# Second pass of the fused attention and int8 FFN kernel: four-deep output buffers and a new order of normalisation steps on the Scalar and Vector engines

A Trainium2 kernel in raw Bass, reviewed for correctness before it was run.

## The reference

~~~python
import numpy as np
import jax
import jax.numpy as jnp
def _softmax(x, axis=-1):
    return jax.nn.softmax(x, axis=axis)
def _gelu(x):
    return jax.nn.gelu(x, approximate=True)
def _silu(x):
    return jax.nn.silu(x)
def _sigmoid(x):
    return jax.nn.sigmoid(x)
def _layernorm(x, axis=-1, eps=1e-05):
    m = jnp.mean(x, axis=axis, keepdims=True)
    v = jnp.var(x, axis=axis, keepdims=True)
    return (x - m) / jnp.sqrt(v + eps)
def _scatter_add(tgt, idx, src, axis=0):
    return tgt.at[idx].add(src)
def _segment_sum(src, seg, n):
    return jax.ops.segment_sum(src, seg, n)
kernel_name = 'mk_seq_postln_d1_jaxref_r4_4725c7'
def setup_inputs(seed: int=0):
    np.random.seed(seed)
    _w = jnp.asarray
    def _L0_attn_setup():
        import jax, jax.numpy as jnp
        import numpy as np
        B, S, D, H = (4, 512, 256, 16)
        DH = D // H
        EPS = 1e-06
        def _phi(t):
            return jax.nn.elu(t) + 1.0
        key = jax.random.key(seed)
        ks = jax.random.split(key, 5)
        scale = 1.0 / np.sqrt(D)
        return {'x': jax.random.normal(ks[0], (B, S, D), dtype=jnp.float32), 'Wq': jax.random.normal(ks[1], (D, D), dtype=jnp.float32) * scale, 'Wk': jax.random.normal(ks[2], (D, D), dtype=jnp.float32) * scale, 'Wv': jax.random.normal(ks[3], (D, D), dtype=jnp.float32) * scale, 'Wo': jax.random.normal(ks[4], (D, D), dtype=jnp.float32) * scale}
    _L0_attn_in = _L0_attn_setup()
    def _L0_ffn_setup():
        import jax, jax.numpy as jnp
        import numpy as np
        EPS = 1e-05
        key = jax.random.key(seed)
        kx, kw, kb = jax.random.split(key, 3)
        B, S, K, N = (8, 2048, 256, 256)
        x = jax.random.normal(kx, (B, S, K), dtype=jnp.float32)
        W = jax.random.normal(kw, (N, K), dtype=jnp.float32) * 0.02
        weight_scale = jnp.maximum(jnp.max(jnp.abs(W), axis=1, keepdims=True) / 127.0, EPS)
        weight_int8 = jnp.clip(jnp.round(W / weight_scale), -128, 127).astype(jnp.int8)
        bias = jax.random.normal(kb, (N,), dtype=jnp.float32) * 0.01
        return {'x': x, 'weight_int8': weight_int8, 'weight_scale': weight_scale, 'bias': bias}
    _L0_ffn_in = _L0_ffn_setup()
    _d = {'L0_attn_x': _L0_attn_in['x'], 'L0_attn_Wq': _L0_attn_in['Wq'], 'L0_attn_Wk': _L0_attn_in['Wk'], 'L0_attn_Wv': _L0_attn_in['Wv'], 'L0_attn_Wo': _L0_attn_in['Wo'], 'L0_ffn_weight_int8': _L0_ffn_in['weight_int8'], 'L0_ffn_weight_scale': _L0_ffn_in['weight_scale'], 'L0_ffn_bias': _L0_ffn_in['bias']}
    _x0 = _d['L0_attn_x']
    _d['L0_attn_x'] = jax.random.normal(jax.random.fold_in(jax.random.key(seed), 1), (1, 4096, 256), dtype=_x0.dtype)
    del _x0
    return _d
def reference(L0_attn_x, L0_attn_Wq, L0_attn_Wk, L0_attn_Wv, L0_attn_Wo, L0_ffn_weight_int8, L0_ffn_weight_scale, L0_ffn_bias):
    def _L0_attn_ref(x, Wq, Wk, Wv, Wo):
        import jax, jax.numpy as jnp
        import numpy as np
        B, S, D, H = (4, 512, 256, 16)
        DH = D // H
        EPS = 1e-06
        def _phi(t):
            return jax.nn.elu(t) + 1.0
        b, s, d = x.shape
        q = _phi((x @ Wq).reshape(b, s, H, DH))
        k = _phi((x @ Wk).reshape(b, s, H, DH))
        v = (x @ Wv).reshape(b, s, H, DH)
        qT = jnp.moveaxis(q, 1, 0)
        kT = jnp.moveaxis(k, 1, 0)
        vT = jnp.moveaxis(v, 1, 0)
        S0 = jnp.zeros((b, H, DH, DH), dtype=x.dtype)
        z0 = jnp.zeros((b, H, DH), dtype=x.dtype)
        def step(carry, qkv):
            Smat, z = carry
            qt, kt, vt = qkv
            Smat = Smat + kt[..., :, None] * vt[..., None, :]
            z = z + kt
            num = jnp.einsum('bhd,bhde->bhe', qt, Smat)
            den = jnp.einsum('bhd,bhd->bh', qt, z)
            out = num / (den[..., None] + EPS)
            return ((Smat, z), out)
        _, outs = jax.lax.scan(step, (S0, z0), (qT, kT, vT))
        out = jnp.moveaxis(outs, 0, 1).reshape(b, s, d)
        return out @ Wo
    def _L0_ffn_ref(x, weight_int8, weight_scale, bias):
        import jax, jax.numpy as jnp
        import numpy as np
        EPS = 1e-05
        B, S, K = x.shape
        x2 = x.reshape(-1, K)
        x_scale = jnp.maximum(jnp.abs(x2).max() / 127.0, EPS)
        x_int8 = jnp.clip(jnp.round(x2 / x_scale), -128, 127).astype(jnp.int8)
        acc_i32 = jax.lax.dot_general(x_int8, weight_int8.T, dimension_numbers=(((1,), (0,)), ((), ())), preferred_element_type=jnp.int32)
        out = acc_i32.astype(jnp.float32) * x_scale * weight_scale.T
        out = out + bias
        return out.reshape(B, S, -1)
    x = L0_attn_x
    x = _layernorm(x + _L0_attn_ref(x, L0_attn_Wq, L0_attn_Wk, L0_attn_Wv, L0_attn_Wo), axis=-1)
    x = _layernorm(x + _L0_ffn_ref(x, L0_ffn_weight_int8, L0_ffn_weight_scale, L0_ffn_bias), axis=-1)
    return x
_drawn_inputs = setup_inputs
def setup_inputs(seed=0):
    import zlib
    import numpy as np
    out = dict(_drawn_inputs(seed))
    spreads = {}
    factors = {'L0_attn_Wq': 6.543, 'L0_attn_Wk': 3.508, 'L0_ffn_bias': 5.853}
    for name, (base, spread) in spreads.items():
        noise = np.random.default_rng([zlib.crc32(name.encode()), seed]).standard_normal(out[name].shape)
        drawn = base * np.exp(spread * noise) if base else spread * noise
        out[name] = jnp.asarray(drawn.astype(out[name].dtype))
    for name, factor in factors.items():
        out[name] = (out[name] * factor).astype(out[name].dtype)
    return out
~~~

## The kernel before

This version passed the check below.

~~~python
import concourse.bass as bass
from concourse import mybir
from contextlib import ExitStack
def linear_attention_int8_ffn_kernel(nc, x, xT, wq, wk, wv, wo, w8T, w_scale, bias, out):
    fp32, fp32r, bf16, int8 = (mybir.dt.float32, mybir.dt.float32r, mybir.dt.bfloat16, mybir.dt.int8)
    ALU = mybir.AluOpType
    ACT = mybir.ActivationFunctionType
    AX = mybir.AxisListType
    P = 128
    S, D = x.shape
    T = S // P
    DK = D // P
    DH = 16
    H = D // DH
    PAIRS = H // 2
    PR = 2 * DH
    PAD = 3 * DH
    RING = 4
    BANKS = 4
    LN_EPS, DEN_EPS, SCALE_FLOOR = 1e-5, 1e-6, 1e-5
    MAGIC = 1.5 * 2.0 ** 23
    G = T // 2
    with ExitStack() as ctx:
        def sb(name, shape, dt=fp32):
            return ctx.enter_context(nc.sbuf_tensor(name, shape, dt))
        def pb(name):
            return ctx.enter_context(nc.psum_tensor(name, [P, 512], fp32))
        def sem(name):
            return ctx.enter_context(nc.semaphore(name))
        X = sb("X", [P, T * D])
        xt = [sb(f"xt{i}", [P, DK, P]) for i in range(2)]
        W = sb("W", [P, DK, 4 * D])
        Whi = sb("Whi", [P, DK, 4 * D], fp32r)
        Wlo = sb("Wlo", [P, DK, 4 * D], fp32r)
        W8 = sb("W8", [P, DK, D // 4], mybir.dt.int32)
        Wb = sb("Wb", [P, DK, D], bf16)
        wscale = sb("wscale", [P, D])
        biasr = sb("biasr", [P, D])
        tri = sb("tri", [P, P])
        anti = sb("anti", [P, P])
        ident = sb("ident", [P, P])
        block_mask = sb("block_mask", [P, P])
        tri_r = sb("tri_r", [P, P], fp32r)
        anti_r = sb("anti_r", [P, P], fp32r)
        eps_col = sb("eps_col", [P, 1])
        magic_col = sb("magic_col", [P, 2])
        xhi = [sb(f"xhi{i}", [P, DK, P], fp32r) for i in range(2)]
        xlo = [sb(f"xlo{i}", [P, DK, P], fp32r) for i in range(2)]
        neg = [sb(f"neg{i}", [P, 2 * D]) for i in range(2)]
        ex = [sb(f"ex{i}", [P, 2 * D]) for i in range(2)]
        phi = [sb(f"phi{i}", [P, 2 * D]) for i in range(2)]
        khl = [sb(f"khl{i}", [P, 2, D], fp32r) for i in range(2)]
        vpad = [sb(f"vpad{i}", [P, PAIRS, PAD]) for i in range(RING)]
        qn = [sb(f"qn{i}", [P, D]) for i in range(2)]
        qz = sb("qz", [P, D])
        den = sb("den", [P, H])
        den_eps = sb("den_eps", [P, H])
        rden = sb("rden", [P, H])
        parity = sb("parity", [P, 2])
        kT = [sb(f"kT{i}", [P, 2, DK, P], fp32r) for i in range(2)]
        qThi = [sb(f"qThi{i}", [P, DK, 2, P], fp32r) for i in range(2)]
        qTlo = [sb(f"qTlo{i}", [P, DK, 2, P], fp32r) for i in range(2)]
        qT = [sb(f"qT{i}", [P, DK, P]) for i in range(RING)]
        state = [sb(f"state{i}", [P, DK, P]) for i in range(RING)]
        A = [sb(f"A{i}", [P, BANKS, 4, P]) for i in range(2)]
        oThi = sb("oThi", [P, DK, P], fp32r)
        oTlo = sb("oTlo", [P, DK, P], fp32r)
        xa = [sb(f"xa{i}", [P, D]) for i in range(2)]
        stats = sb("stats", [P, 6])
        mean_var = [sb(f"mean_var{i}", [P, 2]) for i in range(2)]
        var1 = sb("var1", [P, T])
        absmax = sb("absmax", [P, T])
        std1 = sb("std1", [P, T])
        rstd1 = sb("rstd1", [P, T])
        rowmax = sb("rowmax", [P, T])
        gmax = sb("gmax", [P, 1])
        gmax_all = sb("gmax_all", [P, 1])
        xs = sb("xs", [P, 1])
        inv_xs = sb("inv_xs", [P, 1])
        wxs = sb("wxs", [P, D])
        rinv = sb("rinv", [P, T])
        xv = [sb(f"xv{i}", [P, 2 * D]) for i in range(2)]
        xm = [sb(f"xm{i}", [P, 2 * D]) for i in range(2)]
        xi = [sb(f"xi{i}", [P, 2 * DK, P], bf16) for i in range(2)]
        ff = [sb(f"ff{i}", [P, 2 * D]) for i in range(2)]
        ffx = [sb(f"ffx{i}", [P, 2 * D]) for i in range(2)]
        r2 = [sb(f"r2{i}", [P, 2 * D]) for i in range(RING)]
        stats2 = sb("stats2", [P, 2, 6])
        mv2 = [sb(f"mv2{i}", [P, 2, 2]) for i in range(2)]
        std2 = [sb(f"std2{i}", [P, 2]) for i in range(2)]
        rstd2 = [sb(f"rstd2{i}", [P, 2]) for i in range(2)]
        shift2 = [sb(f"shift2{i}", [P, 2]) for i in range(2)]
        res = [sb(f"res{i}", [P, 2 * D]) for i in range(2)]
        QK = pb("QK")
        VP = pb("VP")
        ZS = pb("ZS")
        TA = pb("TA")
        TB = pb("TB")
        SC = [pb("SC0"), pb("SC1")]
        OY = pb("OY")
        xt_in = [sem("xt_in0"), sem("xt_in1")]
        x_in = [sem("x_in0"), sem("x_in1")]
        w_in = [sem(f"w_in{i}") for i in range(4)]
        ffn_in = sem("ffn_in")
        ones_set = sem("ones_set")
        consts = sem("consts")
        pads_zero = sem("pads_zero")
        w_hi_act = sem("w_hi_act")
        w_hi_dve = sem("w_hi_dve")
        w_lo = sem("w_lo")
        tri_ready = sem("tri_ready")
        x_hi = sem("x_hi")
        x_lo = sem("x_lo")
        qk_done = sem("qk_done")
        v_done = sem("v_done")
        exp_done = sem("exp_done")
        neg_done = sem("neg_done")
        phi_done = sem("phi_done")
        k_hi = sem("k_hi")
        k_lo = sem("k_lo")
        v_ready = sem("v_ready")
        z_done = sem("z_done")
        qz_done = sem("qz_done")
        den_done = sem("den_done")
        den_eps_done = sem("den_eps_done")
        rden_done = sem("rden_done")
        qn_ready = sem("qn_ready")
        kt_done = sem("kt_done")
        kt_hi = sem("kt_hi")
        kt_lo = sem("kt_lo")
        qt_done = sem("qt_done")
        qt_hi = sem("qt_hi")
        qt_lo = sem("qt_lo")
        qt_ready = sem("qt_ready")
        kv_done = sem("kv_done")
        state_ready = sem("state_ready")
        qs_done = sem("qs_done")
        score_done = sem("score_done")
        masked_dve = sem("masked_dve")
        copied_act = sem("copied_act")
        masked_pool = sem("masked_pool")
        av_done = sem("av_done")
        ot_hi = sem("ot_hi")
        ot_lo = sem("ot_lo")
        y_done = sem("y_done")
        xa_done = sem("xa_done")
        stats_done = sem("stats_done")
        mean_done = sem("mean_done")
        centred = sem("centred")
        absmax_done = sem("absmax_done")
        var_kept = sem("var_kept")
        wb_ready = sem("wb_ready")
        std1_done = sem("std1_done")
        rstd1_done = sem("rstd1_done")
        rowmax_done = sem("rowmax_done")
        gmax_done = sem("gmax_done")
        gall_done = sem("gall_done")
        xs_done = sem("xs_done")
        inv_done = sem("inv_done")
        wxs_done = sem("wxs_done")
        rinv_done = sem("rinv_done")
        xv_done = sem("xv_done")
        shift2_done = sem("shift2_done")
        clipped_dve = sem("clipped_dve")
        clipped_pool = sem("clipped_pool")
        xit_done = sem("xit_done")
        xi_ready = sem("xi_ready")
        ffn_done = sem("ffn_done")
        ff_done = sem("ff_done")
        ffx_done = sem("ffx_done")
        r2_done = sem("r2_done")
        stats2_done = sem("stats2_done")
        mv2_done = sem("mv2_done")
        std2_done = sem("std2_done")
        rstd2_done = sem("rstd2_done")
        res_done = sem("res_done")
        stored = [sem("stored0"), sem("stored1")]
        def wait(eng, s, v):
            if not isinstance(v, int) or v > 0:
                eng.wait_ge(s, v)
        def live(t, n=T):
            return not isinstance(t, int) or 0 <= t < n
        def early(n):
            return isinstance(n, int) and 1 <= n <= 2
        def ending(n):
            return isinstance(n, int) and n == T + 1
        def walk(eng, step, first, last, total, unroll):
            for n in range(first):
                step(n, n % unroll)
            with eng.Fori(first, last - unroll + 1, unroll) as n:
                for r in range(unroll):
                    step(n + r, r)
            for n in range(last, total):
                step(n, n % unroll)
        ON_ACT = (1,)
        ON_DVE = tuple(j for j in range(BANKS) if j not in ON_ACT)
        def taken(t, j):
            on, s = (ON_ACT, copied_act) if j in ON_ACT else (ON_DVE, masked_dve)
            return s, len(on) * t + on.index(j) + 1
        STEPS1 = T + 4
        STEPS2 = G + 6
        def pass1(eng, step, last=T):
            walk(eng, step, RING, last, STEPS1, RING)
        def pass2(eng, step):
            walk(eng, step, 2 * RING, G, STEPS2, RING)
        def tile_of(buf, t, n=1):
            return buf[:, bass.ds(t * D, n * D)]
        def pairs16(buf, first, n):
            v = buf[:, first:first + n, :].rearrange("p a (c e) -> p a c e", e=DH)
            return v[:, :, 0:PAD // DH:2, :]
        block = ctx.enter_context(nc.Block())
        @block.sync
        def _(sp):
            def load(n, b):
                if live(n):
                    wait(sp, x_lo, n - 1)
                    sp.dma_start(xt[b][:, :, :], xT[:, bass.ds(n * P, P)].rearrange("(k p) s -> p k s", p=P)).then_inc(xt_in[b], 16)
                    wait(sp, x_in[b], (n - b) * 8)
                    sp.dma_start(tile_of(X, n), x[bass.ds(n * P, P), :]).then_inc(x_in[b], 16)
            def load_w(i, w):
                sp.dma_start(W[:, :, i * D:(i + 1) * D], w.rearrange("(k p) n -> p k n", p=P)).then_inc(w_in[i], 16)
            def load_first(n):
                sp.dma_start(xt[n][:, :, :], xT[:, n * P:(n + 1) * P].rearrange("(k p) s -> p k s", p=P)).then_inc(xt_in[n], 16)
            load_first(0)
            load_w(0, wq)
            load_w(1, wk)
            load_w(2, wv)
            load_first(1)
            load_w(3, wo)
            for n in range(2):
                sp.dma_start(tile_of(X, n), x[n * P:(n + 1) * P, :]).then_inc(x_in[n], 16)
            sp.dma_start(W8[:, :, :], w8T.rearrange("(k p) n -> p k n", p=P)).then_inc(ffn_in, 16)
            sp.dma_start(wscale[:, :], w_scale).then_inc(ffn_in, 16)
            sp.dma_start(biasr[:, :], bias).then_inc(ffn_in, 16)
            with sp.Fori(2, T - 1, 2) as n:
                for b in range(2):
                    load(n + b, b)
            def store(g, r):
                h = g - 6
                if live(h, G):
                    c = r % 2
                    wait(sp, res_done, 2 * h + 2)
                    sp.dma_start(out[bass.ds(h * 2 * P, 2 * P), :].rearrange("(t p) d -> p t d", p=P),
                                 res[c][:, :].rearrange("p (t d) -> p t d", d=D)).then_inc(stored[c], 16)
            pass2(sp, store)
            for b in range(2):
                sp.wait_ge(stored[b], 16 * (G // 2))
        @block.gpsimd
        def _(pool):
            pool.wait_ge(ones_set, 4)
            pool.affine_select(out=tri[:, :], in_=tri[:, :], compare_op=ALU.is_ge, fill=0.0, base=0,
                               pattern=[[1, P]], channel_multiplier=-1).then_inc(consts, 1)
            pool.affine_select(out=anti[:, :], in_=anti[:, :], compare_op=ALU.is_gt, fill=0.0, base=0,
                               pattern=[[-1, P]], channel_multiplier=1).then_inc(consts, 1)
            pool.affine_select(out=ident[:, :], in_=ident[:, :], compare_op=ALU.is_equal, fill=0.0, base=0,
                               pattern=[[1, P]], channel_multiplier=-1).then_inc(consts, 1)
            bm = block_mask[:, :].rearrange("p (a e) -> p a e", e=DH)
            pool.affine_select(out=bm, in_=bm, compare_op=ALU.is_ge, fill=0.0, base=0,
                               pattern=[[-DH, P // DH], [0, DH]], channel_multiplier=1).then_inc(consts, 1)
            pool.wait_ge(consts, 4)
            pool.affine_select(out=bm, in_=bm, compare_op=ALU.is_ge, fill=0.0, base=DH - 1,
                               pattern=[[DH, P // DH], [0, DH]], channel_multiplier=-1).then_inc(consts, 1)
            def step(n, r):
                split_x(n + 1, (r + 1) % 2)
                b = r % 2
                t = n - 2
                if live(t):
                    for i, j in enumerate(ON_ACT):
                        wait(pool, copied_act, len(ON_ACT) * t + i + 1)
                        a = A[b][:, j, :, :]
                        pool.tensor_tensor(a, a, tri[:, :].unsqueeze(1).broadcast_to([P, 4, P]),
                                           ALU.mult).then_inc(masked_pool, 1)
            def split_x(n, b):
                if live(n):
                    wait(pool, x_hi, n + 1)
                    wait(pool, v_done, n - 1)
                    pool.tensor_tensor(xlo[b][:, :, :], xt[b][:, :, :], xhi[b][:, :, :].bitcast(fp32),
                                       ALU.subtract).then_inc(x_lo, 1)
            split_x(0, 0)
            pass1(pool, step, T - RING)
            pool.wait_ge(gmax_done, 1)
            pool.partition_all_reduce(gmax_all[:, :], gmax[:, :], P, bass.bass_isa.ReduceOp.max).then_inc(gall_done, 1)
            def group(g, r):
                if live(g, G):
                    wait(pool, xv_done, 2 * g + 2)
                    wait(pool, xit_done, g - 1)
                h = g - 4
                if live(h, G):
                    wait(pool, res_done, 2 * (h - RING + 1))
                    wait(pool, ffx_done, 2 * h + 2)
                    pool.tensor_tensor(r2[r][:, :].rearrange("p (t d) -> p t d", d=D),
                                       ffx[r % 2][:, :].rearrange("p (t d) -> p t d", d=D),
                                       biasr[:, :].unsqueeze(1).broadcast_to([P, 2, D]), ALU.add).then_inc(r2_done, 1)
                if live(g, G):
                    pool.tensor_scalar(xm[r % 2][:, D:2 * D], xv[r % 2][:, D:2 * D], MAGIC + 127.0, MAGIC - 128.0,
                                       ALU.min, ALU.max).then_inc(clipped_pool, 1)
            pass2(pool, group)
        @block.scalar
        def _(act):
            def k_transposed(n, r, b):
                t = n - 1
                if live(t):
                    wait(act, kt_done, t + 1)
                    wait(act, score_done, BANKS * (t - 1))
                    act.activation(kT[1 - b][:, 0, :, :].rearrange("p k s -> p (k s)"), TA[:, 0:D],
                                   ACT.Copy).then_inc(kt_hi, 1)
            def copy_scores(n, r, b):
                t = n - 2
                if live(t):
                    for j in ON_ACT:
                        wait(act, score_done, BANKS * t + j + 1)
                        wait(act, av_done, t - 1)
                        act.activation(A[b][:, j, :, :].rearrange("p h t -> p (h t)"), SC[j % 2][:, :],
                                       ACT.Copy).then_inc(copied_act, 1)
            def exponential(n, r, b):
                if live(n):
                    wait(act, qk_done, n + 1)
                    act.activation(neg[b][:, :], QK[:, :], ACT.Relu, scale=-1.0).then_inc(neg_done, 1)
                    wait(act, neg_done, n + 1)
                    wait(act, phi_done, n - 1)
                    act.activation(ex[b][:, :], neg[b][:, :], ACT.Exp, scale=-1.0).then_inc(exp_done, 1)
            def k_and_v(n, r, b):
                if live(n):
                    wait(act, phi_done, n + 1)
                    wait(act, z_done, 2 * (n - 1))
                    act.activation(khl[b][:, 0, :], phi[b][:, D:2 * D], ACT.Copy).then_inc(k_hi, 1)
                if live(n):
                    wait(act, v_done, n + 1)
                    wait(act, av_done, n - RING + 1)
                    act.activation(pairs16(vpad[r], 0, PAIRS),
                                   VP[:, 0:D].rearrange("p (a c e) -> p a c e", c=2, e=DH),
                                   ACT.Copy).then_inc(v_ready, 1)
            def q_transposed(n, r, b):
                t = n - 1
                if live(t):
                    wait(act, qt_done, t + 1)
                    wait(act, qs_done, t - RING + 1)
                    wait(act, score_done, BANKS * (t - 1))
                    src = TB[:, 0:D].rearrange("p (k t) -> p k t", k=DK)
                    act.activation(qT[(r - 1) % RING][:, :, :], src, ACT.Copy).then_inc(qt_ready, 1)
                    for odd in range(2):
                        act.activation(qThi[1 - b][:, :, odd, :], src, ACT.Copy,
                                       scale=parity[:, odd:odd + 1]).then_inc(qt_hi, 1)
            def split_next(n, r, b):
                split_x(n + 1, 1 - b)
            def step(n, r):
                b = r % 2
                t = n - 3
                if live(t):
                    wait(act, av_done, t + 1)
                    wait(act, y_done, t)
                    act.activation(oThi[:, :, :].rearrange("p k t -> p (k t)"), OY[:, 0:D],
                                   ACT.Copy).then_inc(ot_hi, 1)
                parts = [k_transposed, split_next, copy_scores, exponential, k_and_v, q_transposed]
                if early(n):
                    parts = [split_next, k_transposed, exponential, copy_scores, q_transposed, k_and_v]
                if early(n) and n == 2:
                    parts[1:3] = exponential, k_transposed
                for part in parts:
                    part(n, r, b)
            def split_x(n, b):
                if live(n):
                    wait(act, xt_in[b], (n - b) * 8 + 16)
                    wait(act, v_done, n - 1)
                    act.activation(xhi[b][:, :, :], xt[b][:, :, :], ACT.Copy).then_inc(x_hi, 1)
            split_x(0, 0)
            for i in (0, 2, 3):
                act.wait_ge(w_in[i], 16)
                act.activation(Whi[:, :, i * D:(i + 1) * D], W[:, :, i * D:(i + 1) * D], ACT.Copy).then_inc(w_hi_act, 1)
            act.wait_ge(pads_zero, RING + 1)
            act.wait_ge(tri_ready, 3)
            pass1(act, step, T - RING)
            act.wait_ge(var_kept, T)
            act.activation(std1[:, :], var1[:, :], ACT.Sqrt, bias=eps_col[:, 0:1]).then_inc(std1_done, 1)
            def group(g, r):
                b = r % 2
                if live(g, G):
                    wait(act, clipped_dve, g - 1)
                    wait(act, clipped_pool, g - 1)
                    for i in range(2):
                        act.activation(xv[b][:, i * D:(i + 1) * D], tile_of(X, 2 * g + i), ACT.Identity,
                                       bias=magic_col[:, 0:1], scale=rinv[:, bass.ds(2 * g + i, 1)]).then_inc(xv_done, 1)
                h = g - 2
                if live(h, G):
                    wait(act, xit_done, h + 1)
                    wait(act, ffn_done, h - 1)
                    act.activation(xi[b][:, :, :].rearrange("p k t -> p (k t)"), [TA, TB][b][:, :], ACT.Identity,
                                   bias=magic_col[:, 1:2]).then_inc(xi_ready, 1)
                h = g - 5
                if live(h, G):
                    c = 1 - b
                    wait(act, mv2_done, 2 * h + 2)
                    act.activation(std2[c][:, :], mv2[c][:, :, 1], ACT.Sqrt, bias=eps_col[:, 0:1]).then_inc(std2_done, 1)
                h = g - 6
                if live(h, G):
                    wait(act, shift2_done, h + 1)
                    wait(act, stored[b], (h - b) * 8)
                    for i in range(2):
                        act.activation(res[b][:, i * D:(i + 1) * D], r2[(r - 6) % RING][:, i * D:(i + 1) * D],
                                       ACT.Identity, bias=shift2[b][:, i:i + 1],
                                       scale=rstd2[b][:, i:i + 1]).then_inc(res_done, 1)
            act.wait_ge(rinv_done, 1)
            pass2(act, group)
        @block.vector
        def _(dve):
            for buf in (tri, anti, ident, block_mask):
                dve.memset(buf[:, :], 1.0).then_inc(ones_set, 1)
            for buf in vpad + [state[0]]:
                dve.memset(buf[:, :, :], 0.0).then_inc(pads_zero, 1)
            dve.memset(eps_col[:, :], LN_EPS).then_inc(ones_set, 1)
            for i, v in enumerate((MAGIC, -MAGIC)):
                dve.memset(magic_col[:, i:i + 1], v).then_inc(ones_set, 1)
            dve.wait_ge(consts, 5)
            dve.tensor_copy(tri_r[:, :], tri[:, :]).then_inc(tri_ready, 1)
            dve.tensor_copy(anti_r[:, :], anti[:, :]).then_inc(tri_ready, 1)
            dve.tensor_reduce(parity[:, :], block_mask[:, :].rearrange("p (a c e) -> p c a e", c=2, e=DH)[:, :, :, 0],
                              AX.X, ALU.add).then_inc(tri_ready, 1)
            dve.wait_ge(w_in[1], 16)
            dve.tensor_copy(Whi[:, :, D:2 * D], W[:, :, D:2 * D]).then_inc(w_hi_dve, 1)
            for i in range(4):
                cols = slice(i * D, (i + 1) * D)
                dve.wait_ge(*((w_hi_dve, 1) if i == 1 else (w_hi_act, (1, 0, 2, 3)[i])))
                dve.tensor_tensor(Wlo[:, :, cols], W[:, :, cols], Whi[:, :, cols].bitcast(fp32),
                                  ALU.subtract).then_inc(w_lo, 1)
            dve.wait_ge(ffn_in, 48)
            dve.tensor_copy(Wb[:, :, :], W8[:, :, :].bitcast(int8)).then_inc(wb_ready, 1)
            dve.wait_ge(pads_zero, RING + 1)
            dve.wait_ge(ones_set, 7)
            dve.wait_ge(tri_ready, 3)
            def mask(t, b, k):
                if k in ON_ACT:
                    return
                wait(dve, score_done, BANKS * t + k + 1)
                wait(dve, av_done, t - 1)
                dve.tensor_tensor(A[b][:, k, :, :], SC[k % 2][:, :].rearrange("p (h t) -> p h t", t=P),
                                  tri[:, :].unsqueeze(1).broadcast_to([P, 4, P]),
                                  ALU.mult).then_inc(masked_dve, 1)
            def k_low(n, r, b, c):
                if live(n):
                    wait(dve, k_hi, n + 1)
                    dve.tensor_tensor(khl[b][:, 1, :], phi[b][:, D:2 * D], khl[b][:, 0, :].bitcast(fp32),
                                      ALU.subtract).then_inc(k_lo, 1)
            def q_low(n, r, b, c):
                if live(n - 1):
                    for odd in range(2):
                        wait(dve, qt_hi, 2 * (n - 1) + odd + 1)
                        dve.scalar_tensor_tensor(out=qTlo[c][:, :, odd, :], in0=qT[(r - 1) % RING][:, :, :],
                                                 scalar=parity[:, odd:odd + 1],
                                                 in1=qThi[c][:, :, odd, :].bitcast(fp32),
                                                 op0=ALU.mult, op1=ALU.subtract).then_inc(qt_lo, 1)
            def centre(n, b):
                t = n - 4
                if live(t):
                    wait(dve, mean_done, t + 1)
                    dve.tensor_scalar(var1[:, bass.ds(t, 1)], mean_var[b][:, 1:2], 0.0, None,
                                      ALU.max).then_inc(var_kept, 1)
                    dve.tensor_scalar(tile_of(X, t), xa[b][:, :], mean_var[b][:, 0:1], None,
                                      ALU.subtract).then_inc(centred, 1)
            def greatest(n, b):
                t = n - 4
                if live(t):
                    wait(dve, centred, t + 1)
                    dve.tensor_reduce(absmax[:, bass.ds(t, 1)], tile_of(X, t), AX.X, ALU.max,
                                      apply_absolute_value=True).then_inc(absmax_done, 1)
            def step(n, r):
                b, c = r % 2, (r + 1) % 2
                t = n - 2
                if live(t) and live(t + 1):
                    wait(dve, kv_done, t + 1)
                    wait(dve, qs_done, t + 2 - RING)
                    dve.tensor_tensor(state[(r - 1) % RING][:, :, :], ZS[:, D:2 * D].rearrange("p (k e) -> p k e", e=P),
                                      block_mask[:, :].unsqueeze(1).broadcast_to([P, DK, P]),
                                      ALU.mult).then_inc(state_ready, 1)
                if live(n - 4):
                    wait(dve, xa_done, n - 3)
                    dve.bn_stats(stats[:, :], xa[b][:, :]).then_inc(stats_done, 1)
                    wait(dve, stats_done, n - 3)
                if live(n - 3):
                    wait(dve, ot_hi, n - 2)
                    dve.tensor_tensor(oTlo[:, :, :].rearrange("p k t -> p (k t)"), OY[:, 0:D],
                                      oThi[:, :, :].rearrange("p k t -> p (k t)").bitcast(fp32),
                                      ALU.subtract).then_inc(ot_lo, 1)
                if live(n - 4):
                    dve.bn_aggr(mean_var[b][:, :], stats[:, :]).then_inc(mean_done, 1)
                if live(n - 2):
                    mask(n - 2, b, 0)
                if live(n - 1):
                    wait(dve, z_done, 2 * n - 1)
                    dve.tensor_tensor(qz[:, :], ZS[:, 0:D], phi[c][:, 0:D], ALU.mult).then_inc(qz_done, 1)
                if not ending(n):
                    centre(n, b)
                if live(n - 1):
                    wait(dve, qz_done, n)
                    dve.tensor_reduce(den[:, :], qz[:, :].rearrange("p (h e) -> p h e", e=DH), AX.X,
                                      ALU.add).then_inc(den_done, 1)
                if live(n - 1):
                    wait(dve, kt_hi, n)
                    dve.tensor_tensor(kT[c][:, 1, :, :].rearrange("p k s -> p (k s)"), TA[:, 0:D],
                                      kT[c][:, 0, :, :].rearrange("p k s -> p (k s)").bitcast(fp32),
                                      ALU.subtract).then_inc(kt_lo, 1)
                if live(n - 1):
                    wait(dve, den_done, n)
                    dve.tensor_scalar(den_eps[:, :], den[:, :], DEN_EPS, None, ALU.add).then_inc(den_eps_done, 1)
                if live(n - 2):
                    mask(n - 2, b, 1)
                if live(n - 1):
                    wait(dve, den_eps_done, n)
                    dve.reciprocal(rden[:, :], den_eps[:, :]).then_inc(rden_done, 1)
                if not ending(n):
                    greatest(n, b)
                if live(n - 1):
                    wait(dve, rden_done, n)
                    wait(dve, qt_done, n - 2)
                    dve.tensor_tensor(qn[c][:, :].rearrange("p (h e) -> p h e", e=DH),
                                      phi[c][:, 0:D].rearrange("p (h e) -> p h e", e=DH),
                                      rden[:, :].unsqueeze(2).broadcast_to([P, H, DH]),
                                      ALU.mult).then_inc(qn_ready, 1)
                if live(n):
                    wait(dve, exp_done, n + 1)
                    wait(dve, kv_done, n - 1)
                    dve.scalar_tensor_tensor(out=phi[b][:, :], in0=QK[:, :], scalar=1.0, in1=ex[b][:, :],
                                             op0=ALU.add, op1=ALU.max).then_inc(phi_done, 1)
                if live(n - 2):
                    mask(n - 2, b, 2)
                t = n - 3
                if live(t):
                    wait(dve, y_done, t + 1)
                    wait(dve, x_in[c], (t - c) * 8 + 16)
                    dve.tensor_tensor(xa[c][:, :], OY[:, D:2 * D], tile_of(X, t), ALU.add).then_inc(xa_done, 1)
                if live(n - 2):
                    mask(n - 2, b, 3)
                if ending(n):
                    centre(n, b)
                    greatest(n, b)
                for part in ((q_low, k_low) if early(n) else (k_low, q_low)):
                    part(n, r, b, c)
            pass1(dve, step)
            dve.wait_ge(std1_done, 1)
            dve.reciprocal(rstd1[:, :], std1[:, :]).then_inc(rstd1_done, 1)
            dve.wait_ge(rstd1_done, 1)
            dve.wait_ge(absmax_done, T)
            dve.tensor_tensor(rowmax[:, :], absmax[:, :], rstd1[:, :], ALU.mult).then_inc(rowmax_done, 1)
            dve.wait_ge(rowmax_done, 1)
            dve.tensor_reduce(gmax[:, :], rowmax[:, :], AX.X, ALU.max).then_inc(gmax_done, 1)
            dve.wait_ge(gall_done, 1)
            dve.tensor_scalar(xs[:, :], gmax_all[:, :], 1.0 / 127.0, SCALE_FLOOR, ALU.mult, ALU.max).then_inc(xs_done, 1)
            dve.wait_ge(xs_done, 1)
            dve.reciprocal(inv_xs[:, :], xs[:, :]).then_inc(inv_done, 1)
            dve.wait_ge(inv_done, 1)
            dve.tensor_scalar(rinv[:, :], rstd1[:, :], inv_xs[:, 0:1], None, ALU.mult).then_inc(rinv_done, 1)
            dve.tensor_scalar(wxs[:, :], wscale[:, :], xs[:, 0:1], None, ALU.mult).then_inc(wxs_done, 1)
            dve.wait_ge(rinv_done, 1)
            dve.wait_ge(wxs_done, 1)
            def group(g, r):
                b = r % 2
                c = 1 - b
                h = g - 3
                if live(h, G):
                    wait(dve, ffn_done, h + 1)
                    dve.tensor_tensor(ff[c][:, :].rearrange("p (t d) -> p t d", d=D),
                                      SC[c][:, :].rearrange("p (t d) -> p t d", d=D),
                                      wxs[:, :].unsqueeze(1).broadcast_to([P, 2, D]),
                                      ALU.mult).then_inc(ff_done, 1)
                    wait(dve, ff_done, h + 1)
                    wait(dve, r2_done, h - 1)
                h = g - 5
                if live(h, G):
                    wait(dve, std2_done, h + 1)
                    dve.reciprocal(rstd2[c][:, :], std2[c][:, :]).then_inc(rstd2_done, 1)
                h = g - 3
                if live(h, G):
                    for i in range(2):
                        dve.scalar_tensor_tensor(out=ffx[c][:, i * D:(i + 1) * D], in0=tile_of(X, 2 * h + i),
                                                 scalar=rstd1[:, bass.ds(2 * h + i, 1)], in1=ff[c][:, i * D:(i + 1) * D],
                                                 op0=ALU.mult, op1=ALU.add).then_inc(ffx_done, 1)
                if live(g, G):
                    wait(dve, xv_done, 2 * g + 1)
                    wait(dve, xit_done, g - 1)
                    dve.tensor_scalar(xm[b][:, 0:D], xv[b][:, 0:D], MAGIC + 127.0, MAGIC - 128.0,
                                      ALU.min, ALU.max).then_inc(clipped_dve, 1)
                h = g - 4
                if live(h, G):
                    wait(dve, r2_done, h + 1)
                    for i in range(2):
                        dve.bn_stats(stats2[:, i, :], r2[r][:, i * D:(i + 1) * D]).then_inc(stats2_done, 1)
                    wait(dve, stats2_done, 2 * h + 2)
                h = g - 5
                if live(h, G):
                    wait(dve, rstd2_done, h + 1)
                    dve.scalar_tensor_tensor(out=shift2[c][:, :], in0=mv2[c][:, :, 0], scalar=-1.0, in1=rstd2[c][:, :],
                                             op0=ALU.mult, op1=ALU.mult).then_inc(shift2_done, 1)
                h = g - 4
                if live(h, G):
                    for i in range(2):
                        dve.bn_aggr(mv2[b][:, i, :], stats2[:, i, :]).then_inc(mv2_done, 1)
            pass2(dve, group)
        @block.tensor
        def _(pe):
            def project(b, bank, width, first, lo_parts=None):
                for i, (xs_, w) in enumerate(((xhi, Whi), (xlo, Whi), (xhi, Wlo))):
                    if i == 2 and lo_parts:
                        pe.wait_ge(w_lo, lo_parts)
                    for k in range(DK):
                        mm = pe.matmul(bank[:, 0:width], xs_[b][:, k, :], w[:, k, first:first + width],
                                       start=(i == 0 and k == 0), stop=(i == 2 and k == DK - 1))
                return mm
            def scores(t, b, j):
                before = taken(t, j - 2) if j >= 2 else taken(t - 1, j + 2)
                wait(pe, *before)
                r = PR * j
                for k in range(DK):
                    for i, (side, q) in enumerate(((0, qThi), (0, qTlo), (1, qThi))):
                        mm = pe.matmul(SC[j % 2][:, k * D:(k + 1) * D], kT[b][r:r + PR, side, k, :],
                                       q[b][r:r + PR, k, :, :].rearrange("p e t -> p (e t)"),
                                       start=(k == 0 and i == 0), stop=(i == 2), skip_group_check=True)
                mm.then_inc(score_done, 1)
            def values(t, b, r):
                wait(pe, masked_dve, len(ON_DVE) * (t + 1))
                wait(pe, masked_pool, len(ON_ACT) * (t + 1))
                for k in range(DK):
                    for odd in range(2):
                        for j in range(BANKS):
                            mm = pe.matmul(OY[PR * j:PR * (j + 1), k * P:(k + 1) * P],
                                           vpad[r][:, 4 * k + j, odd * DH:odd * DH + PR],
                                           A[b][:, j, 2 * k + odd, :], start=False, stop=True,
                                           tile_position=(0, PR * j), skip_group_check=True)
                mm.then_inc(av_done, 1)
            def project_qk(n, b):
                if live(n):
                    wait(pe, x_lo, n + 1)
                    wait(pe, phi_done, n)
                    first = isinstance(n, int) and n == 0
                    project(b, QK, 2 * D, 0, 2 if first else None).then_inc(qk_done, 1)
            def project_out(n):
                t = n - 3
                if live(t):
                    if isinstance(t, int) and t == 0:
                        pe.wait_ge(w_lo, 4)
                    wait(pe, ot_lo, t + 1)
                    for i, (o, w) in enumerate(((oThi, Whi), (oThi, Wlo), (oTlo, Whi))):
                        for k in range(DK):
                            mm = pe.matmul(OY[:, D:2 * D], o[:, k, :], w[:, k, 3 * D:4 * D],
                                           start=(i == 0 and k == 0), stop=(i == 2 and k == DK - 1),
                                           skip_group_check=True)
                    mm.then_inc(y_done, 1)
            def step(n, r):
                b, c = r % 2, (r + 1) % 2
                if early(n):
                    project_qk(n, b)
                t = n - 3
                if live(t):
                    wait(pe, qt_ready, t + 1)
                    wait(pe, state_ready, t)
                    wait(pe, xa_done, t)
                    for k in range(DK):
                        mm = pe.matmul(OY[:, k * P:(k + 1) * P], state[(r - 3) % RING][:, k, :],
                                       qT[(r - 3) % RING][:, k, :], start=(k == 0), stop=True,
                                       skip_group_check=True)
                    mm.then_inc(qs_done, 1)
                    values(t, c, (r - 3) % RING)
                t = n - 2
                if live(t):
                    wait(pe, qt_lo, 2 * (t + 1))
                    wait(pe, kt_lo, t + 1)
                    scores(t, b, 0)
                t = n - 1
                if live(t):
                    wait(pe, k_lo, t + 1)
                    wait(pe, state_ready, t)
                    for i in range(2):
                        mm = pe.matmul(ZS[:, 0:D], tri_r[:, :], khl[c][:, i, :],
                                       start=(isinstance(t, int) and t == 0 and i == 0), stop=True,
                                       skip_group_check=True)
                    mm.then_inc(z_done, 1)
                    wait(pe, kt_lo, t)
                    for k in range(DK):
                        mm = pe.transpose(TA[:, k * P:(k + 1) * P], phi[c][:, D + k * P:D + (k + 1) * P], ident[:, :])
                    mm.then_inc(kt_done, 1)
                if live(n - 2):
                    scores(n - 2, b, 1)
                if not early(n):
                    project_qk(n, b)
                if ending(n):
                    project_out(n)
                if live(n - 2):
                    scores(n - 2, b, 2)
                if live(n):
                    start = isinstance(n, int) and n == 0
                    wait(pe, v_ready, n)
                    if start:
                        pe.wait_ge(w_hi_act, 2)
                    project(b, VP, D, 2 * D, 3 if start else None).then_inc(v_done, 1)
                if not ending(n):
                    project_out(n)
                t = n - 1
                if live(t):
                    wait(pe, qn_ready, t + 1)
                    wait(pe, qt_hi, 2 * t)
                    for k in range(DK):
                        mm = pe.transpose(TB[:, k * P:(k + 1) * P], qn[c][:, k * P:(k + 1) * P], ident[:, :])
                    mm.then_inc(qt_done, 1)
                if live(n - 2):
                    scores(n - 2, b, 3)
                t = n - 1
                if live(t):
                    wait(pe, qz_done, t + 1)
                    for i in range(2):
                        mm = pe.matmul(ZS[:, 0:D], anti_r[:, :], khl[c][:, i, :], start=False, stop=True,
                                       skip_group_check=True)
                    mm.then_inc(z_done, 1)
                    wait(pe, v_ready, t + 1)
                    for k in range(DK):
                        mm = pe.matmul(ZS[:, D + k * P:D + (k + 1) * P], phi[c][:, D + k * P:D + (k + 1) * P],
                                       pairs16(vpad[(r - 1) % RING], 4 * k, 4), start=False, stop=True,
                                       skip_group_check=True)
                    mm.then_inc(kv_done, 1)
            pe.wait_ge(pads_zero, RING + 1)
            pe.wait_ge(w_hi_act, 1)
            pe.wait_ge(w_hi_dve, 1)
            pe.wait_ge(tri_ready, 2)
            pass1(pe, step)
            def group(g, r):
                b = r % 2
                c = 1 - b
                h = g - 1
                if live(h, G):
                    wait(pe, clipped_dve, h + 1)
                    wait(pe, clipped_pool, h + 1)
                    wait(pe, xi_ready, h - 1)
                    for j in range(2 * DK):
                        mm = pe.transpose([TA, TB][c][:, j * P:(j + 1) * P], xm[c][:, j * P:(j + 1) * P], ident[:, :])
                    mm.then_inc(xit_done, 1)
                h = g - 2
                if live(h, G):
                    wait(pe, xi_ready, h + 1)
                    wait(pe, ff_done, h - 1)
                    for i in range(2):
                        for k in range(DK):
                            mm = pe.matmul(SC[b][:, i * D:(i + 1) * D], xi[b][:, i * DK + k, :], Wb[:, k, :],
                                           start=(i == 0 and k == 0), stop=(k == DK - 1), skip_group_check=True)
                    mm.then_inc(ffn_done, 1)
            pe.wait_ge(wb_ready, 1)
            pass2(pe, group)
def kernel(L0_attn_x, L0_attn_Wq, L0_attn_Wk, L0_attn_Wv, L0_attn_Wo,
           L0_ffn_weight_int8, L0_ffn_weight_scale, L0_ffn_bias):
    import numpy as np
    import concourse.bacc as bacc
    from concourse import mybir
    from concourse.bass_utils import run_bass_kernel_spmd
    x = np.ascontiguousarray(L0_attn_x)
    batch, s, d = x.shape
    x = x.reshape(batch * s, d)
    arrays = {
        "x": x,
        "xT": np.ascontiguousarray(x.T),
        "wq": np.ascontiguousarray(L0_attn_Wq),
        "wk": np.ascontiguousarray(L0_attn_Wk),
        "wv": np.ascontiguousarray(L0_attn_Wv),
        "wo": np.ascontiguousarray(L0_attn_Wo),
        "w8T": np.ascontiguousarray(np.asarray(L0_ffn_weight_int8).T).view(np.int32),
        "w_scale": np.ascontiguousarray(np.broadcast_to(np.asarray(L0_ffn_weight_scale).reshape(1, d), (128, d))),
        "bias": np.ascontiguousarray(np.broadcast_to(np.asarray(L0_ffn_bias).reshape(1, d), (128, d))),
    }
    nc = bacc.Bacc("TRN2", target_bir_lowering=False, num_devices=1)
    args = [nc.dram_tensor(f"in_{k}", a.shape, mybir.dt.from_np(a.dtype), kind="ExternalInput").ap()
            for k, a in arrays.items()]
    out = nc.dram_tensor("out", (batch * s, d), mybir.dt.float32, kind="ExternalOutput").ap()
    linear_attention_int8_ffn_kernel(nc, *args, out)
    r = run_bass_kernel_spmd(nc, [{f"in_{k}": a for k, a in arrays.items()}], core_ids=[0])
    return r.results[0]["out"].reshape(batch, s, d)
~~~

## The change

The change lets the final results run further ahead of their stores by giving `res` and `stored` four slots instead of two. On the Scalar engine the second layernorm's square root moves to the head of each group, so its result is ready sooner. On the Vector engine the clip and `bn_stats` move ahead of the reciprocal and the `ffx` residual step, so independent work fills the time those spend waiting. The arithmetic is meant to stay the same.

~~~diff
--- before.py
+++ after.py
@@ -89,9 +89,9 @@
         mv2 = [sb(f"mv2{i}", [P, 2, 2]) for i in range(2)]
         std2 = [sb(f"std2{i}", [P, 2]) for i in range(2)]
         rstd2 = [sb(f"rstd2{i}", [P, 2]) for i in range(2)]
         shift2 = [sb(f"shift2{i}", [P, 2]) for i in range(2)]
-        res = [sb(f"res{i}", [P, 2 * D]) for i in range(2)]
+        res = [sb(f"res{i}", [P, 2 * D]) for i in range(RING)]
         QK = pb("QK")
         VP = pb("VP")
         ZS = pb("ZS")
         TA = pb("TA")
@@ -173,9 +173,9 @@
         mv2_done = sem("mv2_done")
         std2_done = sem("std2_done")
         rstd2_done = sem("rstd2_done")
         res_done = sem("res_done")
-        stored = [sem("stored0"), sem("stored1")]
+        stored = [sem(f"stored{i}") for i in range(RING)]
         def wait(eng, s, v):
             if not isinstance(v, int) or v > 0:
                 eng.wait_ge(s, v)
         def live(t, n=T):
@@ -237,15 +237,15 @@
                     load(n + b, b)
             def store(g, r):
                 h = g - 6
                 if live(h, G):
-                    c = r % 2
+                    c = (r - 6) % RING
                     wait(sp, res_done, 2 * h + 2)
                     sp.dma_start(out[bass.ds(h * 2 * P, 2 * P), :].rearrange("(t p) d -> p t d", p=P),
                                  res[c][:, :].rearrange("p (t d) -> p t d", d=D)).then_inc(stored[c], 16)
             pass2(sp, store)
-            for b in range(2):
-                sp.wait_ge(stored[b], 16 * (G // 2))
+            for c in range(RING):
+                sp.wait_ge(stored[c], 16 * (G // RING))
         @block.gpsimd
         def _(pool):
             pool.wait_ge(ones_set, 4)
             pool.affine_select(out=tri[:, :], in_=tri[:, :], compare_op=ALU.is_ge, fill=0.0, base=0,
@@ -373,8 +373,13 @@
             act.wait_ge(var_kept, T)
             act.activation(std1[:, :], var1[:, :], ACT.Sqrt, bias=eps_col[:, 0:1]).then_inc(std1_done, 1)
             def group(g, r):
                 b = r % 2
+                h = g - 5
+                if live(h, G):
+                    c = 1 - b
+                    wait(act, mv2_done, 2 * h + 2)
+                    act.activation(std2[c][:, :], mv2[c][:, :, 1], ACT.Sqrt, bias=eps_col[:, 0:1]).then_inc(std2_done, 1)
                 if live(g, G):
                     wait(act, clipped_dve, g - 1)
                     wait(act, clipped_pool, g - 1)
                     for i in range(2):
@@ -385,19 +390,15 @@
                     wait(act, xit_done, h + 1)
                     wait(act, ffn_done, h - 1)
                     act.activation(xi[b][:, :, :].rearrange("p k t -> p (k t)"), [TA, TB][b][:, :], ACT.Identity,
                                    bias=magic_col[:, 1:2]).then_inc(xi_ready, 1)
-                h = g - 5
-                if live(h, G):
-                    c = 1 - b
-                    wait(act, mv2_done, 2 * h + 2)
-                    act.activation(std2[c][:, :], mv2[c][:, :, 1], ACT.Sqrt, bias=eps_col[:, 0:1]).then_inc(std2_done, 1)
                 h = g - 6
                 if live(h, G):
                     wait(act, shift2_done, h + 1)
-                    wait(act, stored[b], (h - b) * 8)
+                    c = (r - 6) % RING
+                    wait(act, stored[c], (h - c) * (16 // RING))
                     for i in range(2):
-                        act.activation(res[b][:, i * D:(i + 1) * D], r2[(r - 6) % RING][:, i * D:(i + 1) * D],
+                        act.activation(res[c][:, i * D:(i + 1) * D], r2[c][:, i * D:(i + 1) * D],
                                        ACT.Identity, bias=shift2[b][:, i:i + 1],
                                        scale=rstd2[b][:, i:i + 1]).then_inc(res_done, 1)
             act.wait_ge(rinv_done, 1)
             pass2(act, group)
@@ -560,20 +561,8 @@
                     dve.tensor_tensor(ff[c][:, :].rearrange("p (t d) -> p t d", d=D),
                                       SC[c][:, :].rearrange("p (t d) -> p t d", d=D),
                                       wxs[:, :].unsqueeze(1).broadcast_to([P, 2, D]),
                                       ALU.mult).then_inc(ff_done, 1)
-                    wait(dve, ff_done, h + 1)
-                    wait(dve, r2_done, h - 1)
-                h = g - 5
-                if live(h, G):
-                    wait(dve, std2_done, h + 1)
-                    dve.reciprocal(rstd2[c][:, :], std2[c][:, :]).then_inc(rstd2_done, 1)
-                h = g - 3
-                if live(h, G):
-                    for i in range(2):
-                        dve.scalar_tensor_tensor(out=ffx[c][:, i * D:(i + 1) * D], in0=tile_of(X, 2 * h + i),
-                                                 scalar=rstd1[:, bass.ds(2 * h + i, 1)], in1=ff[c][:, i * D:(i + 1) * D],
-                                                 op0=ALU.mult, op1=ALU.add).then_inc(ffx_done, 1)
                 if live(g, G):
                     wait(dve, xv_done, 2 * g + 1)
                     wait(dve, xit_done, g - 1)
                     dve.tensor_scalar(xm[b][:, 0:D], xv[b][:, 0:D], MAGIC + 127.0, MAGIC - 128.0,
@@ -582,9 +571,24 @@
                 if live(h, G):
                     wait(dve, r2_done, h + 1)
                     for i in range(2):
                         dve.bn_stats(stats2[:, i, :], r2[r][:, i * D:(i + 1) * D]).then_inc(stats2_done, 1)
-                    wait(dve, stats2_done, 2 * h + 2)
+                h = g - 3
+                if live(h, G):
+                    wait(dve, ff_done, h + 1)
+                    wait(dve, r2_done, h - 1)
+                h = g - 5
+                if live(h, G):
+                    wait(dve, std2_done, h + 1)
+                    dve.reciprocal(rstd2[c][:, :], std2[c][:, :]).then_inc(rstd2_done, 1)
+                h = g - 3
+                if live(h, G):
+                    for i in range(2):
+                        dve.scalar_tensor_tensor(out=ffx[c][:, i * D:(i + 1) * D], in0=tile_of(X, 2 * h + i),
+                                                 scalar=rstd1[:, bass.ds(2 * h + i, 1)], in1=ff[c][:, i * D:(i + 1) * D],
+                                                 op0=ALU.mult, op1=ALU.add).then_inc(ffx_done, 1)
+                if live(g - 4, G):
+                    wait(dve, stats2_done, 2 * (g - 4) + 2)
                 h = g - 5
                 if live(h, G):
                     wait(dve, rstd2_done, h + 1)
                     dve.scalar_tensor_tensor(out=shift2[c][:, :], in0=mv2[c][:, :, 0], scalar=-1.0, in1=rstd2[c][:, :],
~~~

## The check

The check is the build for the chip, then a run in the instruction-level simulator with its race detector on. The run must end, and the outputs must be finite and agree with the reference within bounds. The ways it can end:

A. it passes
B. a data race: two accesses to the same memory (SBUF, PSUM or DRAM) that nothing orders, a PSUM bank conflict among them
C. a semaphore race: a wait that different increments can meet, or an increment or clear that is not ordered with a wait and can change what the wait sees
D. deadlock or hang: instructions wait on each other for ever, whether the build finds the cycle, the simulator stops, or the run times out
E. NaN or inf turns up in an output or on the way
F. wrong values: finite, but they differ from the reference by more than the check allows
G. a read of memory that was never written or still holds another tile's data, or an access out of bounds
H. the build refuses the kernel: no space, an operand or instruction that the hardware rules do not allow, or a check of the builder such as low-precision accumulation
I. the chip stops the program with an error

## The review, before the run

Sizes: T = 32, G = 16, RING = 4. `pass2` runs g = 0..7 unrolled, a loop at bases 8 and 12, then g = 16..21 unrolled.

**`res` and `stored`.** The store and the Scalar engine both use `c = (r - 6) % RING`, which equals h % 4 for h = g-6.
- Each slot is stored four times, so the final wait `16 * (G // RING)` = 64 matches.
- Before refilling, the Scalar engine waits for `(h - c) * (16 // RING)`. That is 0, 16, 32, 48 for h = c, c+4, c+8, c+12, exactly the earlier stores of that slot.
- At g = 8 and 9 this is a runtime wait for 0. The passing version already has one in `wait(act, qs_done, t - RING + 1)` at n = 4.
- Two stores on one semaphore never overlap. Store h+4 needs `res_done`, which needs the refill, which waits for store h.
- `r2[c]` is the same index as before.

**Space.** The two new buffers add 4 KiB per partition. The total is about 170 KiB, below the roughly 208 KiB that the Trainium skill's SBUF page calls usable. Two more semaphores fit.

**Deadlock.**
- Scalar step g now starts with `mv2_done` for h = g-5, produced at the end of Vector step g-1.
- Vector step g-1 needs Scalar and Pool step g-1 and PE step g-2.
- Vector `bn_stats` at step g waits for Pool's `r2` of g-4. That needs `ffx` from Vector step g-1, `xv` from Scalar step g, and `res` of g-8 from Scalar step g-2.
- PE step g needs Scalar step g and Vector/Pool step g-1. Every edge goes to an earlier step, or within a step from Scalar to Pool to Vector, from Scalar to PE or from Scalar to the store, so there is no cycle.

**Buffers reached by the moved Vector code.**
- `ff`: the read in `ffx` still follows `wait(dve, ff_done, h + 1)`. The rewrite two steps later follows the previous step's `r2_done` wait, which implies that the old `ffx` finished.
- `ffx`: `wait(dve, r2_done, h - 1)` remains, and the earlier `bn_stats` wait is stronger.
- `rstd2`, `shift2`: `std2_done` for g-5 still comes after `res` of g-7 in Scalar order.
- `mv2`: `bn_aggr` still follows the `std2_done` wait, so the Scalar read of g-6 is over. The read in `shift2` is covered by the same chain.
- `stats2`, write then read: `wait(dve, stats2_done, 2 * (g - 4) + 2)` precedes `bn_aggr`.
- `xv`, `xm`, `xi`, `TA`/`TB` and `SC` keep their waits and bank alternation.

**Least trusted place: reuse of the single `stats2`.** `bn_aggr` at step g-1 reads it and `bn_stats` at step g overwrites it. Previously the `std2_done` wait stood between them, and it implies `mv2_done`.

Now `bn_stats` comes first. For g = 5..15, `wait(dve, xv_done, 2 * g + 1)` closes this, because the Scalar engine passes its `mv2_done` wait before issuing `xv`.

For g = 16..19 there is no clip. The `r2_done` wait leads back only to `ffx` of step g-1, which precedes that step's `bn_aggr`, and `ffn_done` does not cover it either. No semaphore orders the pair there.

It is a write after a read on one in-order engine. The Trainium skill's VectorE page warns that a same-engine read after write needs a semaphore; this is the opposite direction. The older read is issued first, and the new write comes from an instruction behind it. A detector that demands a completion wait for every same-engine pair would report a race here. One that trusts issue order for write-after-read would not. The earlier code offers no clean unguarded pair to settle this.

**Numerics and initialisation.** Formulas and operands are unchanged. Each statistic is produced before use, including at the first live group of each stage.

Chances: A 0.61, B 0.30, C 0.02, D 0.02, E 0.005, F 0.02, G 0.01, H 0.01, I 0.005.

Forecast: A.

## The result

The version failed with a data race.

~~~text
RaceCondition: Single-core race (core 0)
WRITE(stats2) without proper synchronization with prior op READ(stats2) which is DVE instruction #823, but this WRITE is only synchronized with DVE instructions through #821.
Prior Instruction I-1969 : DVE BNStatsAggregate out=[dt.float32@mv21_set:[[4, 128], [1, 2]]] in=[dt.float32@stats2_set:[[12, 128], [1, 6]]]  update:S[mv2_done]++1
Current Instruction I-1976 : DVE BNStats wait:S[r2_done]>=13 out=[dt.float32@stats2_set:[[12, 128], [1, 6]]] in=[dt.float32@r20_set:[[512, 128], [1, 256]]]  update:S[stats2_done]++1
~~~

## The repair

A later version passed the same check. Against the failing version:

~~~diff
--- before.py
+++ after.py
@@ -569,6 +569,7 @@
                                       ALU.min, ALU.max).then_inc(clipped_dve, 1)
                 h = g - 4
                 if live(h, G):
+                    wait(dve, mv2_done, 2 * h)
                     wait(dve, r2_done, h + 1)
                     for i in range(2):
                         dve.bn_stats(stats2[:, i, :], r2[r][:, i * D:(i + 1) * D]).then_inc(stats2_done, 1)
~~~

## Why

The fault is the order in which one `stats2` buffer is reused in pass 2 on the Vector engine. `stats2` has no slots. In each group `bn_aggr` reads it, and `bn_stats` of the next group overwrites it.

Before the change, `wait(dve, std2_done, h + 1)` for h = g-5 stood ahead of `bn_stats` in the group. The Scalar engine raises `std2_done` only after `wait(act, mv2_done, 2 * h + 2)`. Passing that wait therefore proved that both `bn_aggr` of group g-1 had completed. The change moved that wait, together with the reciprocal, below `bn_stats`.

In the groups with a clip, another path closes the gap. `wait(dve, xv_done, 2 * g + 1)` precedes `bn_stats`. The Scalar engine issues `xv` of group g only after its own `mv2_done` wait at the head of that group. That covers g = 5 to 15.

From g = 16 there is no clip, because `live(g, G)` is false. The message can be placed by counting:

- `wait:S[r2_done]>=13` is `h + 1` with h = 12, so g = 16. `r2[r]` with r = 0 is `r20`, as printed.
- The prior read writes `mv21`, which is `mv2[b]` with b = 1. It is `bn_aggr` of g = 15, h = 11.

What the Vector engine knows at that point is as follows.

- `r2_done` 13 comes from Pool after `wait(pool, ffx_done, 2 * h + 2)` = 26, the second `ffx` of g = 15. In that group `shift2` and the two `bn_aggr` come after it.
- If waits take no number, the second `ffx` is #821, `shift2` #822 and the first `bn_aggr` #823. This fits "only synchronized with DVE instructions through #821" exactly. The numbering rule itself is not shown.
- `ffn_done` 14 leads back through `xi_ready` 14 to the Scalar engine's group 15. The `mv2_done` wait there reaches only h = 10.

Program order on the engine is the only thing left, and the detector does not accept it for this write after read. By the same count g = 17, 18 and 19 are unguarded too. The run stopped at the first report, so those trips are not run.

The repair is one line, `wait(dve, mv2_done, 2 * h)`, ahead of `bn_stats` with h = g-4. Each group raises `mv2_done` twice, so 2h is reached only when every `bn_aggr` up to h-1 = g-5, the previous group, has completed. At g = 16 it waits for 24. At g = 4 the value is 0 and the helper skips it. The increments come from earlier instructions of the same engine, so the wait cannot block itself. It is a true completion order between the read and the write, not a way round the check, and the repaired version passed.

The four-slot `res` and `stored`, the Scalar engine's earlier `std2`, and the new place of the `stats2_done` wait are unchanged by the repair. They are not the cause. The `stats2_done` wait orders `bn_stats` before `bn_aggr` of the same group, the opposite direction.

The evidence does not settle what values an unchecked run would give, or what the added wait costs in time.

## On a chip

Nothing shown proves harm on a chip. The Trainium skill's VectorE page measures a same-engine read after write going stale without a semaphore, but gives no case of a write overtaking an earlier read. By the code, in the reported pair the second `bn_aggr` and the `ff` multiply sit between the read and the overwrite (at g = 19 there is no `ff` multiply), so damage looks unlikely, though no hardware run is shown.

## The review in hindsight

The review found the fault itself: the single `stats2`, the lost `std2_done` wait, the cover that `xv_done` gives for g = 5 to 15, and the gap at g = 16 to 19. It also traced `r2_done` back to `ffx` of the previous group, which fits the tool's #821 under the count above. It then chose A.

What went wrong is the conclusion drawn from "It is a write after a read on one in-order engine" and "The earlier code offers no clean unguarded pair to settle this." Both statements hold, but the review took from them that issue order would probably satisfy the detector.

The absence of an unguarded pair was itself a sign. In pass 1 the single buffers reused on the Vector engine have a completion wait between the last read and the next write. `qz` has `wait(dve, den_done, n)`, `den` has `wait(dve, den_eps_done, n)`, and `stats` has the `mean_done` wait in `centre`. The passing kernel never relied on engine order for such a pair, so a first one deserved the larger chance.

## What to carry to other kernels

When a wait is moved later on an engine, list every buffer it was ordering by implication, including reuse by the same engine, and find a new semaphore path for each. Count that path separately for the draining trips after the loop, where stages that carried the order are no longer live. This race detector does not take program order on one Vector engine as ordering a write after a read, so a single-slot scratch buffer needs a completion wait or an explicit drain before it is refilled.
